# A change to a kernel

A Trainium2 kernel in raw Bass. Each change is traced through the code before it is run; then its result is given, and at the end why.

## The inputs

From the reference program:

~~~python
kernel_name = 'mk_seq_preln_d1_jaxref_r8_ea6a46'
_drawn_inputs = setup_inputs
def setup_inputs(seed: int=0):
    np.random.seed(seed)
    _w = jnp.asarray
    def _L0_attn_setup():
        import jax, jax.numpy as jnp
        import numpy as np
        NQ, NKV, HD, SW = (32, 8, 64, 64)
        QM = NQ // NKV
        def _rope_tables(L):
            inv_freq = (1.0 / 1024.0) ** jnp.linspace(0.0, 1.0, HD // 4)
            inv_freq = jnp.concatenate([inv_freq, jnp.zeros(HD // 4)])
            theta = jnp.arange(L, dtype=jnp.float32)[:, None] * inv_freq[None, :]
            return (jnp.cos(theta), jnp.sin(theta))
        def _apply_rope(x, cos, sin):
            x1, x2 = jnp.split(x, 2, axis=-1)
            return jnp.concatenate([x1 * cos + x2 * sin, -x1 * sin + x2 * cos], axis=-1)
        key = jax.random.key(seed)
        k1, k2, k3 = jax.random.split(key, 3)
        B, L, D = (1, 256, 256)
        x = jax.random.normal(k1, (B, L, D), jnp.float32)
        W_qkv = jax.random.normal(k2, (D, (NQ + 2 * NKV) * HD), jnp.float32) * 0.02
        W_out = jax.random.normal(k3, (NQ * HD, D), jnp.float32) * 0.02
        s = jnp.zeros((1, NKV, QM), jnp.float32)
        return {'x': x, 'W_qkv': W_qkv, 'W_out': W_out, 's': s}
    _L0_attn_in = _L0_attn_setup()
    def _L0_ffn_setup():
        import math
        import jax, jax.numpy as jnp
        import numpy as np
        NUM_EXPERTS = 8
        TOP_K = 2
        CAP_FACTOR = 1.25
        D_MODEL = 256
        D_HIDDEN = 1024
        B, S = (4, 256)
        key = jax.random.key(seed)
        ks = jax.random.split(key, 6)
        x = jax.random.normal(ks[0], (B, S, D_MODEL), dtype=jnp.float32)
        gating_w = jax.random.normal(ks[1], (D_MODEL, NUM_EXPERTS), dtype=jnp.float32) * (1.0 / math.sqrt(D_MODEL))
        w1 = jax.random.normal(ks[2], (NUM_EXPERTS, D_MODEL, D_HIDDEN), dtype=jnp.float32) * (1.0 / math.sqrt(D_MODEL))
        b1 = jnp.zeros((NUM_EXPERTS, D_HIDDEN), dtype=jnp.float32)
        w2 = jax.random.normal(ks[3], (NUM_EXPERTS, D_HIDDEN, D_MODEL), dtype=jnp.float32) * (1.0 / math.sqrt(D_HIDDEN))
        b2 = jnp.zeros((NUM_EXPERTS, D_MODEL), dtype=jnp.float32)
        return {'x': x, 'gating_w': gating_w, 'w1': w1, 'b1': b1, 'w2': w2, 'b2': b2}
    _L0_ffn_in = _L0_ffn_setup()
    _d = {'L0_attn_x': _L0_attn_in['x'], 'L0_attn_W_qkv': _L0_attn_in['W_qkv'], 'L0_attn_W_out': _L0_attn_in['W_out'], 'L0_attn_s': _L0_attn_in['s'], 'L0_ffn_gating_w': _L0_ffn_in['gating_w'], 'L0_ffn_w1': _L0_ffn_in['w1'], 'L0_ffn_b1': _L0_ffn_in['b1'], 'L0_ffn_w2': _L0_ffn_in['w2'], 'L0_ffn_b2': _L0_ffn_in['b2']}
    _x0 = _d['L0_attn_x']
    _d['L0_attn_x'] = jax.random.normal(jax.random.fold_in(jax.random.key(seed), 1), (4, 512, 256), dtype=_x0.dtype)
    del _x0
    return _d
def setup_inputs(seed=0):
    import zlib
    import numpy as np
    out = dict(_drawn_inputs(seed))
    spreads = {'L0_attn_s': (0.0, 0.1), 'L0_ffn_b1': (0.0, 0.1), 'L0_ffn_b2': (0.0, 0.1)}
    factors = {}
    for name, (base, spread) in spreads.items():
        noise = np.random.default_rng([zlib.crc32(name.encode()), seed]).standard_normal(out[name].shape)
        drawn = base * np.exp(spread * noise) if base else spread * noise
        out[name] = jnp.asarray(drawn.astype(out[name].dtype))
    for name, factor in factors.items():
        out[name] = (out[name] * factor).astype(out[name].dtype)
    return out
~~~

## The kernel

This version passes the check below. Parts that the changes do not touch are left out, as marked.

~~~python
from contextlib import ExitStack
import concourse.bass as bass
from concourse import mybir
from concourse.alu_op_type import AluOpType as ALU
F32 = mybir.dt.float32
F32R = mybir.dt.float32r
U32 = mybir.dt.uint32
ACT = mybir.ActivationFunctionType
AX = mybir.AxisListType.X
P = 128
B, L, D = 4, 512, 256
T = B * L
TILES = T // P
TPB = L // P
KC = D // P
NKV, QM, HD = 8, 4, 64
NQ = NKV * QM
GROUPS = B * NKV
BAND = 64
GW = QM * HD + 2 * HD
RH = HD // 4
PAIRS = QM // 2
UNITS = QM * TPB
E, HID, CAP, TOPK = 8, 1024, 640, 2
HC = HID // P
SLOTT = CAP // P
HALF = CAP // 2
EPS = 1e-5
# ... lines 29 to 33 left out
BLK = 32
QUADS = P // BLK
BLOCKS = L // BLK
KV, Q01, Q23 = 0, 1, 2
CHUNKS = 3
def moe_layer(nc, x, w_qkv, w_out, sink, gate_w, w1, b1, w2, b2, rope, out):
    ctx = ExitStack()
    with ctx:
# ... lines 42 to 44 left out
        def sem(name):
            return ctx.enter_context(nc.semaphore(name))
        def sb(name, shape, dt=F32, c=ctx):
            return c.enter_context(nc.sbuf_tensor(name, shape, dt))
        banks = [ctx.enter_context(nc.psum_tensor(f"bank{i}", [P, 512], F32)) for i in range(8)]
        FFN2 = banks[3:8]
        PV, SCORE, PROJ = banks[0:4], banks[4:7], banks[7]
# ... lines 52 to 56 left out
        LN_TILES = TILES - TPB
        x_sb = sb("x_sb", [P, TILES, D])
        identity = sb("identity", [P, P])
# ... lines 60 to 65 stand in the diff
        rstd = sb("rstd", [P, LN_TILES])
        rstd_late = sb("rstd_late", [P, LN_TILES])
        bias_late = sb("bias_late", [P, LN_TILES])
# ... lines 69 to 75 left out
        gate_cols = sb("gate_cols", [P, E])
# ... lines 77 to 95 left out
        s_const = sem("s_const")
        s_x_in = [None] + [sem(f"s_x_in{b}") for b in range(1, B)]
        s_w_in = [sem(f"s_w_in{i}") for i in range(2)]
        s_w_hi = sem("s_w_hi")
        s_w_lo = sem("s_w_lo")
# ... lines 101 to 106 left out
        s_small_in = sem("s_small_in")
# ... lines 108 to 111 left out
        s_ln = sem("s_ln")
        s_sink = sem("s_sink")
        s_denom = sem("s_denom")
# ... lines 115 to 118 left out
        s_std = sem("s_std")
        s_norm = sem("s_norm")
        s_norm_turned = sem("s_norm_turned")
        s_xT_hi = sem("s_xT_hi")
# ... lines 123 to 128 stand in the diff
        s_proj = sem("s_proj")
        s_proj_part = sem("s_proj_part")
        s_chunk_out = sem("s_chunk_out")
        s_swapped = [sem(f"s_swapped{i}") for i in range(CHUNKS)]
        s_rot = sem("s_rot")
        s_k_twice = sem("s_k_twice")
        s_v_turned = sem("s_v_turned")
        s_v_next = sem("s_v_next")
# ... lines 137 to 166 left out
        s_gate_cols = sem("s_gate_cols")
# ... lines 168 to 195 left out
        w_raw = [sb(f"w_raw{i}", [P, KC, GW], c=actx) for i in range(2)]
        w_hi = [sb(f"w_hi{i}", [P, KC, GW], F32R, c=actx) for i in range(2)]
        w_lo = [sb(f"w_lo{i}", [P, KC, GW], F32R, c=actx) for i in range(2)]
        xcur = [sb(f"xcur{i}", [P, 2, KC, L], F32R, c=actx) for i in range(2)]
        chunk_sb = [sb(f"chunk_sb{i}", [P, L], c=actx) for i in range(CHUNKS)]
        swap_sb = [sb(f"swap_sb{i}", [P, L], c=actx) for i in range(CHUNKS)]
        rope_sb = sb("rope_sb", [P, 2, L], c=actx)
# ... lines 203 to 208 left out
        v_next = sb("v_next", [P, TPB, HD], c=actx)
        qk_st = [sb(f"qk_st{i}", [P, PAIRS + 1, L], c=actx) for i in range(2)]
# ... lines 211 to 217 left out
        sink_exp = sb("sink_exp", [P, UNITS], c=actx)
# ... lines 219 to 223 left out
        ones, before = recip_wide[:, 0, 0:P], heads_sb[:, 0, 0:P]
# ... lines 225 to 260 left out
        CHUNK_OUT_AT = {-15: KV, -13: Q01, -5: Q23}
        TURN_V_AT, V_NEXT_AT = -8, -7
        ROT_AT = {2: Q23, -12: KV, -11: Q01}
        SPLIT_AT, SECOND_SPLIT_AT = -15, -10
        PV_AT, at = {}, 0
# ... lines 266 to 271 stand in the diff
        Y_FIRST_OUT_AT, Y_OUT_AT, RESIDUAL_AT = 30, 31, 38
        ODD_ORDER = (1, 0)
        LAST_RESIDUAL_AT = {29: 0, 31: 1}
# ... lines 275 to 293 left out
        TURN_X_AT, X2T_AT = {36: 0, 38: 1}, {37: 0, 39: 1}
        STATS_AT, VAR_AT = {36: 1, 37: 3, 38: 0, 39: 2}, 53
        IDS_AT = 41
# ... lines 297 to 305 stand in the diff
                                     gate_cols[:, :].unsqueeze(1).broadcast_to([P, TPB, E]), ALU.mult)
        def mark_chosen(eng):
            return eng.tensor_tensor(chosen[:, :, :], onehot[:, :, 0, :],
                                     onehot[:, :, 1, :], ALU.add)
        def weights_of(eng):
            return eng.tensor_tensor(xn2[:, :, D + 1:ROW], gates[:, :, :],
                                     top_sum[:, :].unsqueeze(2).broadcast_to([P, TPB, E]), ALU.mult)
        def pick(eng):
            return eng.tensor_tensor(picked[:, :, :, :], onehot[:, :, :, :],
# ... lines 315 to 320 stand in the diff
        LATE_RSTD_AT = {2 * UNITS + 5: 0, 7 * UNITS + 5: 1}
        LATE_PERIODS = [3, 4, 5, 6, 8, 9, 13, 14, 15, 16, 17, 22]
        LATE_NORM_AT = {p * UNITS + 2: i for i, p in enumerate(LATE_PERIODS)}
# ... lines 324 to 326 left out
        def xT_part(n, part):
            b, t = divmod(n, TPB)
            return xcur[b % 2][:, part, :, t * P:(t + 1) * P]
# ... lines 330 to 337 stand in the diff
            return PV[2] if last else PROJ
        def count_bank(last):
            return PV[3] if last else PROJ
        def chunk_cols(c):
            return slice(QM * HD, GW) if c == KV else slice((c - Q01) * P, (c - Q01) * P + P)
        block = ctx.enter_context(nc.Block())
        @block.sync
        def _(sp):
            for t in range(TPB):
                sp.dma_start(x_sb[:, t, :], x_rows[:, t, :]).then_inc(s_tile_in[t], 16)
            QW, KW = NQ * HD, NKV * HD
            w_rows = w_qkv.rearrange("(c p) n -> p c n", p=P)
            def load_w(g, j):
                if later(g - 1):
                    sp.wait_ge(s_w_lo, g - 1)
                k = g % NKV
                sp.dma_start(w_raw[j][:, :, 0:QM * HD],
                             w_rows[:, :, bass.ds(k * (QM * HD), QM * HD)]).then_inc(s_w_in[j], 16)
                sp.dma_start(w_raw[j][:, :, QM * HD:QM * HD + HD],
                             w_rows[:, :, bass.ds(k * HD + QW, HD)]).then_inc(s_w_in[j], 16)
                sp.dma_start(w_raw[j][:, :, QM * HD + HD:GW],
                             w_rows[:, :, bass.ds(k * HD + (QW + KW), HD)]).then_inc(s_w_in[j], 16)
            def swap_halves(g, c):
                q = g * CHUNKS + c
                sp.wait_ge(s_chunk_out, q + 1)
                for base in (0,) if c == KV else (0, HD):
                    for to, of in ((0, HD // 2), (HD // 2, 0)):
                        sp.dma_start(swap_sb[c][base + to:base + to + RH, :],
                                     chunk_sb[c][base + of:base + of + RH, :]).then_inc(s_swapped[c], 16)
            def k_twice(g, j):
                sp.wait_ge(s_rot, g * CHUNKS + 1)
                sp.dma_start(qk_st[j][HD:P, PAIRS, :], qk_st[j][0:HD, PAIRS, :]).then_inc(s_k_twice, 16)
            def v_out(g):
                sp.wait_ge(s_v_next, g + 1)
                if g > 0:
                    sp.wait_ge(s_v_in[(g - 1) % 2], ((g - 1) // 2 + 1) * (16 * QUADS))
                sp.dma_start(v_rows, v_next[:, :, :].rearrange("p t d -> p (t d)")).then_inc(s_v_out, 16)
            def v_in(g, j):
# ... lines 376 to 378 left out
                for a in range(QUADS):
                    sp.dma_start(v_quads[j][a * BLK:(a + 1) * BLK, :, :],
                                 v_rows.rearrange("(c j) n -> j c n", j=BLK)).then_inc(s_v_in[j], 16)
# ... lines 382 to 386 left out
            def recip_spread(g):
# ... lines 388 to 390 left out
                for p in range(PAIRS):
                    sp.dma_start(recip_wide[p * HD:(p + 1) * HD, :, :].rearrange("p a (c i) -> p a c i", i=BLK),
                                 recip_rows.rearrange("(x a c) i -> x a c i", x=1, a=QUADS)[:, :, p * 8:p * 8 + 8, :]
                                 .broadcast_to([HD, QUADS, 8, BLK])).then_inc(s_recip_in, 16)
            load_w(0, 0)
            sp.dma_start(rope_sb[:, :, :], rope).then_inc(s_small_in, 16)
            sp.dma_start(sink_all[:, :], sink.rearrange("a k m -> a (k m)").partition_broadcast(P)
# ... lines 398 to 406 stand in the diff
                sp.dma_start(out_rows[:, b * TPB:(b + 1) * TPB, :],
                             x_sb[:, b * TPB:(b + 1) * TPB, :]).then_inc(s_out_init, 16)
            for g in range(GROUPS - 1):
# ... lines 410 to 449 left out
        def _(pool):
# ... lines 451 to 456 left out
            nc.gpsimd.affine_select(out=identity[:, :], in_=identity[:, :], compare_op=ALU.not_equal, fill=1.0,
                                    base=0, pattern=[[-1, P]], channel_multiplier=1).then_inc(s_const, 1)
            for buf in swap_sb:
                nc.gpsimd.memset(buf[:, :], 0.0)
            own(nc.gpsimd.memset(x2T[:, 0:KC + 1, :], 0.0))
            nc.gpsimd.memset(x2T[:, KC, 0:1].bitcast(U32), int(NOWHERE)).then_inc(s_const, 1)
            def split(g, j, half):
# ... lines 464 to 475 stand in the diff
                                   pattern=[[-BLK, 2 * TPB - 1], [-P, QUADS], [-1, BLK]], base=P * a + (TPB - 1) * BLK,
                                   channel_multiplier=1, allow_small_or_imprecise_dtypes=True))
# ... lines 478 to 488 left out
            nc.gpsimd.tensor_copy(before_r[:, :], before[:, :]).then_inc(s_const, 1)
# ... lines 490 to 492 left out
            def rotate(g, j, c):
                q = g * CHUNKS + c
                rows = slice(0, HD) if c == KV else slice(0, P)
                pool.wait_ge(s_chunk_out, q + 1)
                pool.wait_ge(s_swapped[c], g * 32 if c == KV else g * 64 if c == Q01 else (g + 1) * 64)
                if c == KV and g > 1:
                    pool.wait_ge(s_scores, (g - 1) * UNITS)
                straight, swapped = chunk_sb[c][rows, :], swap_sb[c][rows, :]
                base = before_group + (q - Q23) * ROT_STEPS
                nc.gpsimd.tensor_tensor(straight, straight, rope_sb[rows, 0, :], ALU.mult).then_inc(s_pool, 1)
                nc.gpsimd.tensor_tensor(swapped, swapped, rope_sb[rows, 1, :], ALU.mult).then_inc(s_pool, 1)
                pool.wait_ge(s_pool, base + 2)
                if q == Q23:
                    pool.wait_ge(s_rot, Q23)
                nc.gpsimd.tensor_tensor(qk_st[j][rows, PAIRS if c == KV else c - Q01, :], straight, swapped,
                                        ALU.add).then_inc(s_rot, 1)
# ... lines 509 to 572 left out
            def add_rows(e):
# ... lines 574 to 576 left out
                for s in range(SLOTT):
                    pool.wait_ge(s_weighted, e * SLOTT + s + 1)
                    nc.gpsimd.indirect_dma_start(
                        out_tokens, bass.IndirectOffsetOnAxis(ap=slots[e % 2][:, s, D:D + 1].bitcast(U32), axis=0),
                        expert_sb[:, s, :], None, bounds_check=T - 1, oob_is_err=False,
                        compute_op=ALU.add).then_inc(s_added, 16)
# ... lines 583 to 589 left out
        def _(act):
            def square_root(part):
                nc.scalar.activation(std[:, part], var_eps[:, part], ACT.Sqrt).then_inc(s_std, 1)
            def root(n, part):
                act.wait_ge(s_var, n + 1)
                square_root(part)
            def norm_hi(n):
                act.wait_ge(s_norm_turned, n + 1)
                if n // TPB > 1:
                    act.wait_ge(s_proj, (n // TPB - 1) * NKV * CHUNKS)
                nc.scalar.activation(xT_part(n, 0), norm_bank(n)[:, 0:D].rearrange("p (c q) -> p c q", c=KC),
                                     ACT.Copy).then_inc(s_xT_hi, 1)
            def chunk_out(g, c):
                q = g * CHUNKS + c
# ... lines 604 to 619 stand in the diff
                    chunk_out(g, CHUNK_OUT_AT[n])
                if n == V_NEXT_AT:
                    v_copy(g)
                if 0 <= n < UNITS:
                    act.wait_ge(s_neg_max, g * UNITS + n + 1)
                    nc.scalar.activation(probs[(g * UNITS + n) % RING][:, :], probs[(g * UNITS + n) % RING][:, :], ACT.Exp,
                                         bias=neg_max[j][:, n:n + 1], scale=-1.0,
                                         accum_out=sums[j][:, n:n + 1]).then_inc(s_probs, 1)
                if n == Y_FIRST_OUT_AT and g < GROUPS - 1:
# ... lines 629 to 631 left out
                    nc.scalar.activation(y_sb[1][:, 1, :], PV[3][:, 0:D], ACT.Copy).then_inc(s_y_first_out, 1)
                if n == Y_OUT_AT and g < GROUPS - 1:
                    act.wait_ge(s_y, 2 * g + 2 + 1)
                    nc.scalar.activation(y_sb[1][:, 0, :], PV[1][:, 0:D], ACT.Copy).then_inc(s_y_out, 1)
                    if later(g):
                        act.wait_ge(s_residual, 2 * g)
                    for second in range(2):
                        ins = nc.scalar.activation(y_sb[0][:, second, :], PV[2 * second][:, 0:D], ACT.Copy)
                    ins.then_inc(s_y_out, 1)
                if n == SINK_AT:
                    act.wait_ge(s_sink_arg, g + 1)
# ... lines 643 to 657 stand in the diff
            def load_wo(k):
                for p in range(PAIRS):
                    act.dma_start(wo_sb[p * HD:(p + 1) * HD, 2 * k:2 * k + 2, :],
                                 w_out.rearrange("(k m d) n -> d k m n", m=QM, d=HD)[:, k, 2 * p:2 * p + 2, :]
# ... lines 662 to 675 left out
            def w2_split(e, half):
                if half == 0:
                    act.wait_ge(s_w2_in, e * 16 + 16)
                    if e == 0:
                        act.wait_ge(s_rot, GROUPS * CHUNKS)
                    if e > 1:
                        act.wait_ge(s_expert, (e - 1) * SLOTT)
                rows = slice(half * (HC // 2), (half + 1) * (HC // 2))
# ... lines 684 to 686 left out
            def act_ahead(m):
                if m == W1_IN_AT:
                    act.wait_ge(s_proj, GROUPS * CHUNKS)
# ... lines 690 to 692 left out
                if m in W1_HI_AT:
                    w1_split(0, W1_HI_AT[m])
                if m in W2_HI_AT:
# ... lines 696 to 702 stand in the diff
                    zero_rows(m // UNITS)
                if m in LATE_STD_AT:
                    root(1 + LATE_STD_AT[m], LATE_PARTS[LATE_STD_AT[m]])
                if m in LATE_NORM_AT:
# ... lines 707 to 709 left out
                    nc.scalar.activation(xn1, x_sb[:, TPB + i, :], ACT.Identity,
                                         bias=bias_late[:, i:i + 1], scale=rstd_late[:, i:i + 1]).then_inc(s_norm, 1)
# ... lines 712 to 714 left out
            def norm2(b, t):
# ... lines 716 to 719 left out
                nc.scalar.activation(xn2[:, t, 0:D], x_sb[:, b * TPB + t, :], ACT.Identity,
                                     bias=norm_bias[:, t:t + 1], scale=rstd[:, t:t + 1]).then_inc(s_norm2, 1)
            def act_route(r, b, last):
# ... lines 723 to 728 stand in the diff
                    act.wait_ge(s_zero_rows, 16 * E)
                    nc.scalar.activation(x2T[:, half * 4:half * 4 + 4, :],
                                         turned_bank(half, last)[:, :].rearrange("p (c q) -> p c q", c=4),
                                         ACT.Copy).then_inc(s_x2T, 1)
                if r in NORM2_AT and not last:
# ... lines 734 to 741 left out
                if r == WEIGHTS_AT and last:
                    norm2(b, 0)
                    act.wait_ge(s_neg_top, b + 1)
                    nc.scalar.activation(gates[:, :, :], gates[:, :, :], ACT.Exp).then_inc(s_gate_exp, 1)
# ... lines 746 to 748 left out
            act.wait_ge(s_residual, 2 * GROUPS)
            act.wait_ge(s_b1_turned, 1)
            nc.scalar.activation(b1_sb[:, :, :], PV[3][:, 0:E * HC].rearrange("p (e c) -> p e c", e=E),
                                 ACT.Copy).then_inc(s_b1, 1)
# ... lines 753 to 759 left out
            def relus(e):
                for c in range(HC):
# ... lines 762 to 765 left out
                    for half in range(2):
                        ins = nc.scalar.activation(hidden[c % 2][:, half * HALF:(half + 1) * HALF],
                                                   banks[4 + 2 * (c % 2) + half][:, 0:HALF], ACT.Relu,
                                                   bias=b1_sb[:, e, c:c + 1])
# ... lines 770 to 786 left out
        def _(dve):
# ... lines 788 to 816 left out
            def dve_step(n, g, j):
# ... lines 818 to 856 left out
                if n in LAST_RESIDUAL_AT and g == GROUPS - 1:
# ... lines 858 to 861 left out
                    nc.vector.tensor_tensor(x_sb[:, t:t + 2, :], x_sb[:, t:t + 2, :],
                                            PV[half][:, :].rearrange("p (t d) -> p t d", t=2),
                                            ALU.add).then_inc(s_residual, 1)
                    if half == 1:
                        dve.wait_ge(s_norm2, (B - 1) * TPB)
                        for a in range(TPB):
                            if a % 2 == 0:
# ... lines 869 to 897 stand in the diff
            def dve_route(r, b, last):
                def step(ins):
                    route_steps[0] += 1
                    ins.then_inc(s_route, 1)
                    dve.wait_ge(s_route, route_steps[0])
                if r in STATS_AT and not last:
# ... lines 904 to 906 left out
                    dve.wait_ge(s_residual, b * (2 * NKV) + (2 * NKV - t % 2))
# ... lines 908 to 913 left out
                if r == CENTRE_AT:
                    dve.wait_ge(s_logits, b + 1)
                    dve.wait_ge(s_mean_part, b + 1)
                    nc.vector.tensor_tensor(logits[:, :, :], logits_bank(last)[:, 0:TPB * E].rearrange("p (t e) -> p t e", e=E),
                                            mean_part[:, :, :], ALU.subtract).then_inc(s_centred, 1)
# ... lines 919 to 960 left out
                if r == PICK_AT:
                    dve.wait_ge(s_place, b + 1)
                    pick(nc.vector).then_inc(s_picked, 1)
                    if not last:
                        nc.vector.tensor_tensor(slot_base[:, :], slot_base[:, :], batch_total[:, :],
                                                ALU.add).then_inc(s_slot_base, 1)
                if r == INDICES_AT:
# ... lines 968 to 972 left out
                    nc.vector.scalar_tensor_tensor(scatter_idx[:, :].rearrange("p (t c) -> p t c", c=TOPK),
                                                   full[:, :, :], NOWHERE, slot_f[:, :, :],
                                                   ALU.mult, ALU.add).then_inc(s_routed, 1)
                if r == WEIGHTS_AT:
                    dve.wait_ge(s_gate_exp, b * TPB + (1 if last else TPB))
                    if last:
                        step(nc.vector.tensor_reduce(gate_sum[:, :], gates[:, :, :], AX, ALU.add))
                        step(nc.vector.tensor_tensor(mean_part[:, :, :], gates[:, :, :], chosen[:, :, :].bitcast(F32), ALU.mult))
                        step(nc.vector.tensor_reduce(top_sum[:, :], mean_part[:, :, :], AX, ALU.add))
                    step(nc.vector.scalar_tensor_tensor(top_sum[:, :], gate_sum[:, :], 1e-8, top_sum[:, :], ALU.mult, ALU.add))
                    nc.vector.reciprocal(top_sum[:, :], top_sum[:, :]).then_inc(s_top_inv, 1)
                    if later(b):
# ... lines 985 to 1004 stand in the diff
                    i = LATE_STATS_AT[m]
                    dve.wait_ge(s_x_in[1 + i // TPB], 16)
                    ln(nc.vector.bn_stats(stats[:, i, :], x_sb[:, TPB + i, :]))
                    ln(nc.vector.bn_aggr(mean_var[:, i, :], stats[:, i, :]))
                if m in LATE_VAR_AT:
                    var_of(LATE_PARTS[LATE_VAR_AT[m]])
                if m in LATE_RSTD_AT:
                    i = LATE_RSTD_AT[m]
                    part = LATE_PARTS[i]
# ... lines 1014 to 1016 left out
                    nc.vector.tensor_copy(rstd_late[:, part], rstd[:, part]).then_inc(s_late, 1)
            all_periods(dve, dve_step, dve_route, dve_ahead)
            def slots_split(e):
                for c in range(3):
                    n0, n1 = c * 512, min(KC * CAP, c * 512 + 512)
                    dve.wait_ge(s_slots_hi, e * 3 + (c + 1))
                    nc.vector.tensor_tensor(slots_lo[:, n0:n1], banks[c][:, 0:n1 - n0],
                                            slots_hi[:, n0:n1].bitcast(F32), ALU.subtract).then_inc(s_slots_lo, 1)
            def hidden_split(e):
                if later(e):
                    dve.wait_ge(s_expert, e * SLOTT)
                for c in range(HC):
# ... lines 1029 to 1032 left out
                    nc.vector.tensor_tensor(hidden_lo[:, c, :], hidden[c % 2][:, :],
                                            hidden_hi[:, c, :].bitcast(F32), ALU.subtract).then_inc(s_hidden_lo, 1)
            def rows_out(e):
                if later(e):
                    dve.wait_ge(s_added, e * SLOTT * 16)
                for s in range(SLOTT):
                    dve.wait_ge(s_expert, e * SLOTT + (s + 1))
                    nc.vector.tensor_tensor(expert_sb[:, s, :], FFN2[s][:, 0:D],
                                            b2_sb[:, e, :], ALU.add).then_inc(s_expert_sb, 1)
# ... lines 1042 to 1049 left out
        def _(pe):
            start_ahead(pe, "pe")
            pe.wait_ge(s_const, 2)
            def turn_norm(n):
                pe.wait_ge(s_norm, n + 1)
                for kc in range(KC):
                    ins = nc.tensor.transpose(norm_bank(n)[:, kc * P:(kc + 1) * P],
                                              xn2[:, n, kc * P:(kc + 1) * P] if n < TPB else xn1[:, kc * P:(kc + 1) * P],
                                              identity[:, :])
                ins.then_inc(s_norm_turned, 1)
            def pe_ahead(m):
                if m in LATE_TURN_AT:
                    pe.wait_ge(s_chunk_out, (m // UNITS + 1) * CHUNKS + Q01 + 1)
# ... lines 1063 to 1076 stand in the diff
                if second:
                    pe.wait_ge(s_proj_part, g * 2)
                else:
                    pe.wait_ge(s_w_lo, g + 1)
                    pe.wait_ge(s_xT_lo, (g // NKV + 1) * TPB)
                    pe.wait_ge(s_chunk_out, g * CHUNKS)
                    if g > 2:
                        pe.wait_ge(s_y_first_out, g - 2)
                for kc in range(KC):
                    for m, (part, w) in enumerate([(0, w_hi[j]), (1, w_hi[j]), (0, w_lo[j])]):
                        for p in range(2):
                            c, rows = (KV, Q01)[(p + second) % 2], slice(p * HD, (p + 1) * HD)
                            ins = nc.tensor.matmul(chunk_bank(c)[:, :], w[rows, kc, chunk_cols(c)],
                                                   xcur[g // NKV % 2][rows, part, kc, :],
                                                   start=(second == 0 and kc == 0 and m == 0),
                                                   stop=(second == 1 and kc == KC - 1 and m == 2))
# ... lines 1093 to 1099 stand in the diff
                    pe.wait_ge(s_centred, g // NKV)
                if g % NKV == 5 and g > NKV:
                    pe.wait_ge(s_place, g // NKV)
# ... lines 1103 to 1115 stand in the diff
                    U = g * UNITS + n
                    if n == 0:
                        pe.wait_ge(s_rot, g * CHUNKS + Q01 + 1)
                        pe.wait_ge(s_k_twice, g * 16 + 16)
                    if n == UNITS // 2:
                        pe.wait_ge(s_rot, g * CHUNKS + Q23 + 1)
                    if later(U - 1):
                        pe.wait_ge(s_neg_max, U - 1)
                    for hh in range(2):
                        half = slice(hh * HD, (hh + 1) * HD)
                        nc.tensor.matmul(SCORE[SCORE_OF[n // 2][hh]][:, :], qk_st[j][half, h // 2, t * P:(t + 1) * P],
                                         qk_st[j][half, PAIRS, :], start=True, stop=True).then_inc(s_scores, 1)
# ... lines 1128 to 1134 stand in the diff
                        if later(2 * g):
                            pe.wait_ge(s_y_out, 2 * g)
                        if g + 2 < GROUPS:
                            pe.wait_ge(s_chunk_out, (g + 2) * CHUNKS + KV + 1)
                    for blk in PV_AT[n]:
                        c, d = divmod(blk, TPB)
                        for a in range(QUADS):
                            rows = slice(a * BLK, (a + 1) * BLK)
                            for p in range(PAIRS):
                                ins = nc.tensor.matmul(PV[a][p * HD:(p + 1) * HD, 0:2 * P],
                                                       v_quads[j][rows, d, c * HD:(c + 1) * HD],
                                                       probs_t[j][rows, blk, p * 2 * P:(p + 1) * 2 * P],
# ... lines 1147 to 1152 stand in the diff
                    project(g, j, PROJ_AT[n])
                if n in Y_AT:
                    half = Y_AT[n]
                    pe.wait_ge(s_heads, 2 * g + (half if g == GROUPS - 1 else 1) + 1 + 1)
                    if g < NKV and half == 0:
                        pe.wait_ge(s_wo_in[g % 2], (g // 2 + 1) * (16 * PAIRS))
# ... lines 1159 to 1165 left out
                    else:
                        if half == 1:
                            pe.wait_ge(s_y_part, 2 * g + 2)
                        for second in (half, 1 - half):
                            for h in range(2):
                                for p in range(PAIRS):
                                    a, rows = 2 * second + (p + half) % 2, slice(p * HD, (p + 1) * HD)
                                    ins = nc.tensor.matmul(
                                        PV[a][:, 0:D], heads_sb[rows, a, h * P:(h + 1) * P],
                                        wo_sb[rows, (g % NKV) * 2 + h, :],
                                        start=(half == 0 and h == 0), stop=(half == 1 and h == 1))
                                    if h == 1 and half == 0 and second == 1:
                                        ins.then_inc(s_y_part, 1)
                                    if h == 1 and half == 1:
# ... lines 1180 to 1197 stand in the diff
                    if last:
                        pe.wait_ge(s_heads, 2 * GROUPS + 1)
                    else:
                        pe.wait_ge(s_chunk_out, (b * NKV + NKV + 3) * CHUNKS + Q01 + 1)
                    if half == 1 and not last:
                        pe.wait_ge(s_x2T, 2 * b + 1)
                    pe.wait_ge(s_residual, b * (2 * NKV) + (2 * NKV - 1 + half if last else 2 * NKV))
# ... lines 1205 to 1210 left out
                if r == LOGITS_AT:
                    if last:
                        pe.wait_ge(s_heads, 2 * GROUPS + 1)
                    else:
                        pe.wait_ge(s_chunk_out, (b * NKV + NKV + 4) * CHUNKS + Q01 + 1)
# ... lines 1216 to 1222 left out
                if r == COUNT_AT:
                    pe.wait_ge(s_chosen, b + 1)
                    if last:
                        pe.wait_ge(s_heads, 2 * GROUPS + 1)
                    else:
                        pe.wait_ge(s_chunk_out, (b * NKV + NKV + 5) * CHUNKS + Q01 + 1)
# ... lines 1229 to 1235 left out
                    if not last:
                        ins = nc.tensor.matmul(count_bank(last)[:, TPB * E:2 * TPB * E].rearrange("p (t e) -> p t e", e=E),
                                               ones_r[:, :], chosen[:, :, :], start=True, stop=True)
                    ins.then_inc(s_prefix, 1)
            all_periods(pe, pe_step, pe_route, pe_ahead)
            pe.wait_ge(s_bias_in, 32)
# ... lines 1242 to 1248 stand in the diff
                    pe.wait_ge(s_slots_lo, e * 3)
                    pe.wait_ge(s_hidden, e * HC)
                for m in range(KC * SLOTT):
                    kc, s = divmod(m, SLOTT)
# ... lines 1253 to 1323 left out
~~~

## The check

Each version is built for the chip and then run in the instruction-level simulator with its race detector on. The run must end, and the outputs must be finite and agree with the reference within bounds. A version can fail by a data race, a semaphore race, a deadlock, NaN or inf, wrong values, a read of memory that it has not written, or a refusal by the build. The simulator fills memory that was never written with NaN and refuses most reads of bytes that still belong to an earlier tile.

## Change 1, to the kernel above

~~~diff
--- before.py
+++ after.py
@@ -60,6 +60,7 @@
         stats = sb("stats", [P, LN_TILES, 6])
         mean_var = sb("mean_var", [P, LN_TILES, 2])
         var_eps = sb("var_eps", [P, LN_TILES])
+        eps_col = sb("eps_col", [P, 1])
         std = sb("std", [P, LN_TILES])
         rstd0 = sb("rstd0", [P, LN_TILES])
         newton = sb("newton", [P, LN_TILES])
@@ -123,6 +124,8 @@
         s_xT_lo = sem("s_xT_lo")
         s_late = sem("s_late")
         s_turn = sem("s_turn")
+        s_eps = sem("s_eps")
+        s_w_first = sem("s_w_first")
         s_ahead = sem("s_ahead")
         s_mask = sem("s_mask")
         s_tile_in = [sem(f"s_tile_in{t}") for t in range(TPB)]
@@ -266,6 +269,7 @@
         for n, blocks in [(20, 5), (22, 5), (24, 6)]:
             PV_AT[n] = range(at, at + blocks)
             at += blocks
+        WARM_AT = (4, 6, 12, 14)
         SINK_AT, DENOM_AT, RECIP_AT = 15, 16, 17
         HEADS_AT = 25
         Y_AT = {28: 0, 30: 1}
@@ -297,9 +301,9 @@
         LOGITS_AT, MEAN_PART_AT, STD_AT, CENTRE_AT = 52, 53, 53, 54
         TOP_AT, INDEX_AT = 56, 57
         ONEHOT_AT, COUNT_AT, RSTD_AT, PLACE_AT = 69, 70, 70, 71
-        NORM2_AT, GATE_EXP_AT = {84: 0, 86: 1, 101: 2, 103: 3}, {85: (0, 1), 87: (2, 3)}
-        PICK_AT, INDICES_AT, WEIGHTS_AT = 85, 86, 101
-        SCATTER_AT = {105: (0, 1), 115: (2, 3, 4, 5), 121: (6, 7)}
+        NORM2_AT, GATE_EXP_AT = {84: 0, 85: 1, 87: 2, 88: 3}, {71: (0, 1), 73: (2, 3)}
+        PICK_AT, INDICES_AT, WEIGHTS_AT = 85, 86, 86
+        SCATTER_AT = {99: (0, 1), 105: (2, 3), 115: (4, 5), 121: (6, 7)}
         ROUTE_STEPS = 122
         def mean_part_of(eng):
             return eng.tensor_tensor(mean_part[:, :, :], mean_var[:, 0:TPB, 0].unsqueeze(2).broadcast_to([P, TPB, E]),
@@ -315,6 +319,7 @@
                                      prefix[:, :, :].unsqueeze(2).broadcast_to([P, TPB, TOPK, E]), ALU.mult)
         LATE_STATS_AT = {10: 0, 13: 1, UNITS + 3: 2, UNITS + 4: 3}
         LATE_STATS_AT |= {(2 + i // 2) * UNITS + 6 + i % 2: TPB + i for i in range(2 * TPB)}
+        GATE_COLS_AT = 7
         LATE_PARTS = [slice(0, TPB), slice(TPB, LN_TILES)]
         LATE_VAR_AT = {UNITS + 5: 0, 6 * UNITS + 5: 1}
         LATE_STD_AT = {UNITS + 5: 0, 6 * UNITS + 7: 1}
@@ -330,8 +335,10 @@
         NORM_BANKS = banks[0:4]
         def norm_bank(n):
             return NORM_BANKS[n] if n < TPB else PROJ
-        def chunk_bank(c):
-            return PV[3] if c == KV else PROJ
+        def chunk_bank(c, g=1):
+            return PV[3] if c == KV else PV[1] if c == Q23 and g == 0 else PROJ
+        def turned_v_bank(g):
+            return PV[0] if g == 0 else PROJ
         def turned_bank(half, last):
             return PV[2 + half] if last else PROJ
         def logits_bank(last):
@@ -398,9 +405,9 @@
                          .rearrange("p a n -> p (a n)")).then_inc(s_sink_in, 16)
             sp.dma_start(gate_sb[:, :, :], gate_w.rearrange("(c p) e -> p c e", p=P)).then_inc(s_gate_in, 16)
             load_w(1, 1)
+            swap_halves(0, Q23)
             v_out(0)
             v_in(0, 0)
-            swap_halves(0, Q23)
             load_w(2, 0)
             def out_init(b):
                 sp.wait_ge(s_residual, (b + 1) * 2 * NKV)
@@ -464,12 +471,18 @@
                 pool.wait_ge(s_w_in[j], half * 48 + 48)
                 if later(g - 1):
                     pool.wait_ge(s_proj, (g - 1) * CHUNKS)
-                nc.gpsimd.tensor_copy(w_hi[j][:, :, :], w_raw[j][:, :, :]).then_inc(s_w_hi, 1)
+                if g > 1:
+                    nc.gpsimd.tensor_copy(w_hi[j][:, :, :], w_raw[j][:, :, :]).then_inc(s_w_hi, 1)
                 pool.wait_ge(s_w_hi, g + 1)
                 if g == 0:
                     pool.wait_ge(s_norm, TPB)
-                nc.gpsimd.tensor_tensor(w_lo[j][:, :, :], w_raw[j][:, :, :], w_hi[j][:, :, :].bitcast(F32),
-                                        ALU.subtract).then_inc(s_w_lo, 1)
+                    for c in (KV, Q01, Q23):
+                        nc.gpsimd.tensor_tensor(w_lo[j][:, :, chunk_cols(c)], w_raw[j][:, :, chunk_cols(c)],
+                                                w_hi[j][:, :, chunk_cols(c)].bitcast(F32),
+                                                ALU.subtract).then_inc(s_w_lo if c == Q23 else s_w_first, 1)
+                else:
+                    nc.gpsimd.tensor_tensor(w_lo[j][:, :, :], w_raw[j][:, :, :], w_hi[j][:, :, :].bitcast(F32),
+                                            ALU.subtract).then_inc(s_w_lo, 1)
             pool.wait_ge(s_const, 2)
             for a in range(QUADS):
                 own(nc.gpsimd.iota(mask[a * BLK:(a + 1) * BLK, :].rearrange("p (t c j) -> p t c j", c=QUADS, j=BLK),
@@ -604,16 +617,16 @@
                 act.wait_ge(s_proj, q + 1 if g == 0 or c == Q23 else g * CHUNKS + 2)
                 if g > 0:
                     act.wait_ge(s_rot, q - CHUNKS + 1)
-                if c == Q23:
+                if c == Q23 and g > 0:
                     act.wait_ge(s_v_turned, g + 1)
                 nc.scalar.activation(chunk_sb[c][:, :].rearrange("p (c a i) -> p a c i", a=QUADS, i=BLK),
-                                     chunk_bank(c)[:, :].rearrange("p (a c i) -> p a c i", a=QUADS, i=BLK),
+                                     chunk_bank(c, g)[:, :].rearrange("p (a c i) -> p a c i", a=QUADS, i=BLK),
                                      ACT.Copy).then_inc(s_chunk_out, 1)
             def v_copy(g):
                 act.wait_ge(s_v_turned, g + 1)
                 if g > 0:
                     act.wait_ge(s_v_out, g * 16)
-                nc.scalar.activation(v_next[:, :, :], PROJ[:, 0:TPB * HD].rearrange("p (c d) -> p c d", d=HD),
+                nc.scalar.activation(v_next[:, :, :], turned_v_bank(g)[:, 0:TPB * HD].rearrange("p (c d) -> p c d", d=HD),
                                      ACT.Copy).then_inc(s_v_next, 1)
             def act_step(n, g, j):
                 if n in CHUNK_OUT_AT:
@@ -643,15 +656,32 @@
                     if later(g):
                         act.wait_ge(s_denom, g)
                     nc.scalar.activation(sink_exp[:, :], sink_arg[:, :], ACT.Exp).then_inc(s_sink_exp, 1)
-            root(0, slice(0, TPB))
+            def w_high(j):
+                act.wait_ge(s_w_in[j], 48)
+                nc.scalar.activation(w_hi[j][:, :, :], w_raw[j][:, :, :], ACT.Copy).then_inc(s_w_hi, 1)
+            def spread(rows):
+                return rows.rearrange("p (c a i) -> p a c i", a=QUADS, i=BLK)
+            def taken(rows):
+                return rows.rearrange("p (a c i) -> p a c i", a=QUADS, i=BLK)
+            act.wait_ge(s_ln, 2 * TPB)
+            act.wait_ge(s_eps, 1)
+            nc.scalar.activation(std[:, 0:TPB], mean_var[:, 0:TPB, 1], ACT.Sqrt, bias=eps_col[:, 0:1]).then_inc(s_std, 1)
+            w_high(0)
+            act.wait_ge(s_const, 2)
+            nc.scalar.activation(sink_exp[:, 0:1], identity[:, 0:1], ACT.Exp)
             for n in range(TPB):
                 norm_hi(n)
-            act.wait_ge(s_const, 1)
-            nc.scalar.activation(sink_exp[:, 0:1], identity[:, 0:1], ACT.Exp)
-            chunk_out(0, KV)
-            chunk_out(0, Q01)
+            w_high(1)
+            act.wait_ge(s_proj, KV + 1)
+            nc.scalar.activation(spread(chunk_sb[KV][HD:P, :]), taken(PV[3][HD:P, :]), ACT.Copy).then_inc(s_chunk_out, 1)
+            act.wait_ge(s_proj, Q01 + 1)
+            for h in (0, HD):
+                for to, of in ((h, h + HD // 2), (h + HD // 2, h)):
+                    ins = nc.scalar.activation(spread(swap_sb[Q01][to:to + HD // 2, :]), taken(PROJ[of:of + HD // 2, :]),
+                                               ACT.Copy)
+            ins.then_inc(s_chunk_out, 1)
+            chunk_out(0, Q23)
             v_copy(0)
-            chunk_out(0, Q23)
             def load_x(b):
                 act.dma_start(x_sb[:, b * TPB:(b + 1) * TPB, :],
                              x_rows[:, b * TPB:(b + 1) * TPB, :]).then_inc(s_x_in[b], 16)
@@ -696,7 +726,7 @@
                     w2_split(0, W2_HI_AT[m])
                 if m in X_LOAD_AT:
                     load_x(X_LOAD_AT[m])
-                if m < NKV * UNITS and m % UNITS == 8:
+                if m < NKV * UNITS and m % UNITS == 9:
                     load_wo(m // UNITS)
                 if m < E * UNITS and m % UNITS == 13:
                     act.wait_ge(s_const, 2)
@@ -723,6 +753,9 @@
                 if r == (X2T_LAST + 1 if last else STD_AT):
                     act.wait_ge(s_var, b + 4)
                     square_root(slice(0, TPB))
+                    if last:
+                        act.wait_ge(s_denom, GROUPS)
+                        nc.scalar.activation(sink_exp[:, 0:1], identity[:, 0:1], ACT.Exp)
                 if r in X2T_AT:
                     half = X2T_AT[r]
                     act.wait_ge(s_x_turned, b * 2 + half + 1)
@@ -869,29 +902,40 @@
                                 dve.wait_ge(s_residual, 2 * g + a // 2 + 1)
                             ln(nc.vector.bn_stats(stats[:, a, :], x_sb[:, (B - 1) * TPB + a, :]))
                             ln(nc.vector.bn_aggr(mean_var[:, a, :], stats[:, a, :]))
+            nc.vector.memset(eps_col[:, :], EPS).then_inc(s_eps, 1)
             nc.vector.memset(recip[:, :], 0.0)
             layernorm(0, 0, TPB)
             for n in range(TPB):
                 normalise(n, n)
             for n in range(TPB):
                 norm_lo(n)
-            def rotate(c):
-                rows = slice(0, HD) if c == KV else slice(0, P)
-                dve.wait_ge(s_chunk_out, c + 1)
-                chunk, turned = chunk_sb[c], swap_sb[c]
-                for h in range(0, rows.stop, HD):
-                    for to, of in ((h, h + HD // 2), (h + HD // 2, h)):
-                        ins = nc.vector.tensor_tensor(turned[to:to + HD // 2, :], chunk[of:of + HD // 2, :],
-                                                      rope_sb[of:of + HD // 2, 1, :], ALU.mult)
-                ins.then_inc(s_turn, 1)
-                dve.wait_ge(s_turn, 2 * c + 1)
-                nc.vector.tensor_tensor(chunk[rows, :], chunk[rows, :], rope_sb[rows, 0, :], ALU.mult).then_inc(s_turn, 1)
-                dve.wait_ge(s_turn, 2 * c + 2)
-                if c == KV:
-                    nc.vector.tensor_tensor(qk_st[0][HD:P, PAIRS, :], chunk[rows, :], turned[rows, :],
-                                            ALU.subtract).then_inc(s_k_twice, 16)
-                nc.vector.tensor_tensor(qk_st[0][rows, PAIRS if c == KV else c - Q01, :], chunk[rows, :],
-                                        turned[rows, :], ALU.subtract).then_inc(s_rot, 1)
+            def spread(rows):
+                return rows.rearrange("p (c a i) -> p a c i", a=QUADS, i=BLK)
+            def times_cos(c, rows):
+                return nc.vector.tensor_tensor(spread(chunk_sb[c][rows, :]),
+                                               chunk_bank(c)[rows, :].rearrange("p (a c i) -> p a c i", a=QUADS, i=BLK),
+                                               spread(rope_sb[rows, 0, :]), ALU.mult).then_inc(s_turn, 1)
+            def rotate_k():
+                rows = slice(0, HD)
+                dve.wait_ge(s_proj, KV + 1)
+                dve.wait_ge(s_const, 2)
+                for to, of in ((0, HD // 2), (HD // 2, 0)):
+                    nc.vector.tensor_tensor(spread(swap_sb[KV][to:to + HD // 2, :]),
+                                            PV[3][of:of + HD // 2, :].rearrange("p (a c i) -> p a c i", a=QUADS, i=BLK),
+                                            spread(rope_sb[of:of + HD // 2, 1, :]), ALU.mult).then_inc(s_turn, 1)
+                times_cos(KV, rows)
+                dve.wait_ge(s_turn, 3)
+                nc.vector.tensor_tensor(qk_st[0][HD:P, PAIRS, :], chunk_sb[KV][rows, :], swap_sb[KV][rows, :],
+                                        ALU.subtract).then_inc(s_k_twice, 16)
+                nc.vector.tensor_tensor(qk_st[0][rows, PAIRS, :], chunk_sb[KV][rows, :], swap_sb[KV][rows, :],
+                                        ALU.subtract).then_inc(s_rot, 1)
+            def rotate_q():
+                dve.wait_ge(s_chunk_out, Q01 + 1)
+                times_cos(Q01, slice(0, P))
+                nc.vector.tensor_tensor(swap_sb[Q01][:, :], swap_sb[Q01][:, :], rope_sb[:, 1, :], ALU.mult).then_inc(s_turn, 1)
+                dve.wait_ge(s_turn, 5)
+                nc.vector.tensor_tensor(qk_st[0][:, 0, :], chunk_sb[Q01][:, :], swap_sb[Q01][:, :],
+                                        ALU.add).then_inc(s_rot, 1)
             dve.wait_ge(s_sink_in, 16)
             nc.vector.tensor_scalar(sink_neg[:, :], sink_all[:, :], -1.0, None, ALU.mult).then_inc(s_sink, 1)
             dve.wait_ge(s_sink, 1)
@@ -985,20 +1029,20 @@
                         dve.wait_ge(s_scattered, b * (16 * TPB * TOPK))
                     dve.wait_ge(s_top_inv, b + 1)
                     weights_of(nc.vector).then_inc(s_weights, 1)
+            dve.wait_ge(s_small_in, 16)
+            rotate_k()
+            rotate_q()
             dve.wait_ge(s_ahead, 1)
             nc.vector.tensor_scalar(mask_ge[:, :], mask[:, :], 0.0, MASKED, ALU.is_ge, ALU.mult).then_inc(s_mask, 1)
             dve.wait_ge(s_mask, 1)
             nc.vector.scalar_tensor_tensor(mask[:, :], mask[:, :], float(BAND), mask_ge[:, :],
                                            ALU.is_lt, ALU.mult).then_inc(s_mask, 1)
-            dve.wait_ge(s_small_in, 16)
-            dve.wait_ge(s_const, 2)
-            rotate(KV)
-            rotate(Q01)
-            dve.wait_ge(s_gate_cols, 1)
-            nc.vector.tensor_copy(gate_cols[:, :], PV[2][:, 0:E])
             dve.wait_ge(s_mask, 2)
             dve.wait_ge(s_const, 3)
             def dve_ahead(m):
+                if m == GATE_COLS_AT:
+                    dve.wait_ge(s_gate_cols, 1)
+                    nc.vector.tensor_copy(gate_cols[:, :], PV[2][:, 0:E])
                 if m in LATE_LO_AT:
                     norm_lo(TPB + LATE_LO_AT[m])
                 if m in LATE_STATS_AT:
@@ -1063,14 +1107,14 @@
                     turn_norm(TPB + LATE_TURN_AT[m])
             def project(g, j, c):
                 q = g * CHUNKS + c
-                if c == KV:
-                    pe.wait_ge(s_w_lo, g + 1)
-                    pe.wait_ge(s_xT_lo, (g // NKV + 1) * TPB)
-                if c == Q23:
+                if g == 0:
+                    pe.wait_ge(s_w_lo if c == Q23 else s_w_first, 1 if c == Q23 else c + 1)
+                    pe.wait_ge(s_xT_lo, TPB)
+                else:
                     pe.wait_ge(s_v_next, g + 1)
                 for kc in range(KC):
                     for m, (part, w) in enumerate([(0, w_hi[j]), (1, w_hi[j]), (0, w_lo[j])]):
-                        ins = nc.tensor.matmul(chunk_bank(c)[:, :], w[:, kc, chunk_cols(c)], xcur[g // NKV % 2][:, part, kc, :],
+                        ins = nc.tensor.matmul(chunk_bank(c, g)[:, :], w[:, kc, chunk_cols(c)], xcur[g // NKV % 2][:, part, kc, :],
                                                start=(kc == 0 and m == 0), stop=(kc == KC - 1 and m == 2))
                 ins.then_inc(s_proj, 1)
             def project_pair(g, j, second):
@@ -1093,7 +1137,7 @@
                             if kc == KC - 1 and m == 2:
                                 ins.then_inc((s_proj_part, s_proj)[second], 1)
             def turn_v(g):
-                pe.wait_ge(s_chunk_out, g * CHUNKS + Q01 + 1)
+                pe.wait_ge(s_chunk_out, g * CHUNKS + (Q01 if g > 0 else KV) + 1)
                 if g % NKV == 3 and g > NKV:
                     pe.wait_ge(s_x2T, 2 * (g // NKV))
                 if g % NKV == 4 and g > NKV:
@@ -1103,13 +1147,13 @@
                 if g - 1 in LATE_PERIODS:
                     pe.wait_ge(s_xT_lo, TPB + LATE_PERIODS.index(g - 1) + 1)
                 for c in range(TPB):
-                    ins = nc.tensor.transpose(PROJ[:, c * HD:(c + 1) * HD],
+                    ins = nc.tensor.transpose(turned_v_bank(g)[:, c * HD:(c + 1) * HD],
                                               chunk_sb[KV][HD:P, c * P:(c + 1) * P],
                                               identity[HD:P, HD:P])
                 ins.then_inc(s_v_turned, 1)
-            def keep_warm(count):
+            def keep_warm(count, bank, with_rows):
                 for _ in range(count):
-                    nc.tensor.matmul(PROJ[:, :], identity[:, :], x_sb[:, 0:2, :], start=True, stop=True)
+                    nc.tensor.matmul(bank[:, :], identity[:, :], with_rows, start=True, stop=True)
             def pe_step(n, g, j):
                 if 0 <= n < UNITS and n % 2 == 0:
                     h, t = head_tile(n)
@@ -1128,7 +1172,7 @@
                 if n in PV_AT:
                     if PV_AT[n][0] == 0 and g == GROUPS - 1:
                         pe.wait_ge(s_chunk_out, GROUPS * CHUNKS)
-                        keep_warm(2)
+                        keep_warm(2, PROJ, x_sb[:, 0:2, :])
                     if PV_AT[n][0] == 0:
                         pe.wait_ge(s_turned, g * (UNITS // 2) + UNITS // 2)
                         pe.wait_ge(s_v_in[j], (g // 2) * (16 * QUADS) + 16 * QUADS)
@@ -1147,6 +1191,9 @@
                                                        start=(blk == 0), stop=(blk == BLOCKS - 1))
                     if blk == BLOCKS - 1:
                         ins.then_inc(s_pv, 1)
+                if g == 0 and n in WARM_AT:
+                    pe.wait_ge(s_v_next, 1)
+                    keep_warm(1, PV[0], x_sb[:, 0:2, :])
                 if n in PROJ_PAIR_AT:
                     project_pair(g, j, PROJ_PAIR_AT[n])
                 if n in PROJ_AT:
@@ -1180,18 +1227,18 @@
                                         ins.then_inc((s_y, s_y_high)[second], 1)
                 if n == TURN_V_AT:
                     turn_v(g)
+            keep_warm(3, SCORE[0], swap_sb[0][:, :])
             for n in range(TPB):
                 turn_norm(n)
-            project(0, 0, KV)
-            project(0, 0, Q01)
-            turn_v(0)
-            project(0, 0, Q23)
+            for c in (KV, Q01, Q23):
+                project(0, 0, c)
             pe.wait_ge(s_gate_in, 16)
             pe.wait_ge(s_const, 3)
             pe.wait_ge(s_xT_lo, TPB)
             for kc in range(KC):
                 ins = nc.tensor.matmul(PV[2][:, 0:E], ones[:, :], gate_sb[:, kc, :], start=(kc == 0), stop=(kc == KC - 1))
             ins.then_inc(s_gate_cols, 1)
+            turn_v(0)
             def pe_route(r, b, last):
                 if r in TURN_X_AT:
                     half = TURN_X_AT[r]
@@ -1242,7 +1289,7 @@
             pe.wait_ge(s_place, B)
             nc.tensor.transpose(PV[3][:, 0:E * HC], b1_rows[:, :], identity[0:E * HC, 0:E * HC]).then_inc(s_b1_turned, 1)
             pe.wait_ge(s_scattered, 16 * TILES * TOPK)
-            keep_warm(2)
+            keep_warm(2, PROJ, x_sb[:, 0:2, :])
             def turn_slots(e):
                 pe.wait_ge(s_slots_in[e % 2], (e // 2) * 16 + 16)
                 if later(e):
~~~

### Trace

1. Hunks in order.
 - Adds `eps_col` [P,1] and the semaphores `s_eps` and `s_w_first`.
 - Adds `WARM_AT`.
 - Moves `NORM2_AT`, `GATE_EXP_AT`, `WEIGHTS_AT` and `SCATTER_AT`; adds `GATE_COLS_AT`.
 - For group 0, `chunk_bank(Q23)` becomes PV[1] and the turned V goes to PV[0].
 - SP issues `swap_halves(0, Q23)` before `v_out(0)`.
 - Pool drops the `w_hi` copy for g = 0 and 1, and makes `w_lo` of group 0 in three parts.
 - ACT gains a biased Sqrt, `w_high`, a half copy of KV and a swapped copy of Q01; `load_wo` goes to step 9; one dummy Exp moves and one is added.
 - DVE gets `rotate_k` and `rotate_q`, reading PSUM; the gate copy goes to m = 7.
 - PE gets `keep_warm` with a bank, new waits in `project`, and `turn_v(0)` last.

2. Sqrt. Does `s_ln >= 8` cover four tiles? The visible `ln(bn_stats)`, `ln(bn_aggr)` pairs give two increments a tile, so 4 tiles give 8. The body of `layernorm` is left out. `eps_col` is written by the DVE memset with `s_eps`, and ACT waits on it. The later Newton steps still wait on `s_std`. A [P,1] SBUF bias is legal.

3. Weights. ACT waits `s_w_in[j] >= 48` (three DMAs of 16), then `s_w_hi` goes to 1 and 2. Pool waits `s_w_hi, g + 1` before the subtract. For g = 2 Pool writes `w_hi[0]` after `s_proj >= 3`, and its increment to 3 follows its own g = 1 wait for 2, so two writers of the semaphore are ordered. `load_w(2, 0)` waits `s_w_lo >= 1`, which follows `w_high(0)`. PE takes `s_w_first` 1, 2, then `s_w_lo` 1; Pool issues the parts as KV, Q01, Q23. Closed.

4. Start-up cycle? ACT: `s_ln`, `w_high(0)`, `s_const >= 2`. Pool raises `s_const` to 2 before any split. `norm_hi` needs PE turns, which need `s_norm` from DVE, which needs `s_std`, given first. `w_high(1)` needs only SP's early `load_w(1, 1)`. PE's gate matmul needs `s_const` 3; Pool reaches it before `split(0)`, whose waits include `s_w_hi` 1 and `s_norm` 4. `turn_v(0)` needs `s_chunk_out` 1, then `v_copy(0)`. SP waits `s_chunk_out` 3, then `s_v_next` 1, the order in which ACT gives them. No cycle in the printed lines.

5. Warm-up read. `swap_sb[0]` is zeroed by Pool between the two `s_const` increments, and PE waits for 2. SCORE[0] is bank 4, unused then. `rotate_k` overwrites `swap_sb[KV]` only after `s_proj >= 1`, later on PE. No NaN and no race.

6. Banks. The norm banks 0 to 3 are free once `s_xT_lo >= 4`, which PE awaits before each project. PV[3] KV: ACT reads partitions 64 to 127, DVE 0 to 63. The PSUM page of the Trainium skill puts collisions at bank × 32-partition quadrant, so these halves may run together. PROJ: ACT reads it in four swap copies, and DVE reads it after `s_chunk_out >= 2`, on the last copy. `chunk_out(0, Q23)` reads PV[1] meanwhile. The gate uses PV[2] and the turned V PV[0]: all distinct.

7. Does the next PE write of PV[3] and PROJ follow the DVE reads? `project_pair(1, ...)` waits `s_w_lo` 2 and `s_chunk_out` 3. The latter is ACT's and does not cover DVE. What covers it is `pe.wait_ge(s_rot, g * CHUNKS + Q01 + 1)` = 2 in group 0's n == 0 step, raised after both DVE reads. `PROJ_PAIR_AT` and `all_periods` are left out. The `s_y_first_out, g - 2` wait (copy at 30 of group g-3, i.e. -18) and the chunk out at -15 suggest the pair begins near n = -16, the same m = 0 as that score. If group 0's step is emitted first, it is ordered; the reverse order would leave a race. This stays open on unseen lines.

8. Values. Before, K was `chunk*cos - turned` with `turned[to] = chunk[of]*rope[of,1]`; `rotate_k` computes the same from PSUM with both sides in the (a c i) view. `rotate_q` takes plainly swapped rows, multiplies by `rope[:,1]` and adds, which is Pool's form. ACT swaps 32 rows a half where the DMA swaps RH = 16. Do the extra rows harm? Their frequency is zero, so the sine is 0 and the product leaves 0 in `swap_sb` for later groups. `s_turn`: 2 + 1 = 3, then 4 and 5; the waits are 3 and 5. Operands start at 0, 32, 64 or 96, and the DVE products that read PSUM have one PSUM and one SBUF input. Legal.

9. Reuse in group 1. ACT's `chunk_out(1, KV)` waits `s_rot >= 1`, and Q01 waits 2, so `chunk_sb` is free; SP's swaps follow those outs. `chunk_sb[KV][64:128]` was read by `turn_v(0)`, and ACT passed `s_v_turned` 1. `s_k_twice` gets 16 from DVE, as before.

10. Gate copy at m = 7 reads PV[2]; the first PV write there is group 0's n = 20. PE's n = 14 score waits `s_neg_max >= 13`; DVE raises those units around steps well past 7. Ordered. `gate_cols` is used at r of about 53. The warm matmuls at 4, 6, 12, 14 write PV[0] after `s_v_next >= 1`, before n = 20 restarts it. Group 0's Q23 in PV[1] was read before `s_chunk_out` 3, and the PV step waits for 7.

11. Routing moves. Gate Exps at 71 and 73 follow TOP at 56 and precede WEIGHTS at 86, whose wait is `b * TPB + TPB`. `weights_of` writes columns D+1 and up, after `s_scattered` of the batch before; `norm2` writes 0:D. Scatters from 99 follow all norms (88) and weights (86). All eight pairs remain. For the last batch ACT and DVE share step 86: ACT Exp raises `s_gate_exp`, DVE waits for it. Whether `gates` serves as scratch between 57 and 84 lies in unseen lines.

12. Dummy Exp at the end writes `sink_exp` after `s_denom >= GROUPS`, long since raised. Whether another tensor already shares those bytes is not printed. `load_wo` at step 9 still precedes the Y matmul at 28.

13. Nothing printed fails. The riskiest access is the DVE read of PROJ in `times_cos(Q01, ...)`, closed by PE's `s_rot >= 2` at group 0's first score, provided that precedes `project_pair(1, ...)`. A pass is expected; the leftover risk is a data race there or in a hidden alias.

Verdict before the run: it passes the check (chance of passing: 73 in 100).

### Result

The version passed the check. It also gave the right result on a Trainium2 chip.

## Why change 1 passed

A near version failed with a data race:

~~~text
PsumBankConflict: PSUM bank conflict (core 0): Activation READ(bank3) and the earlier DVE READ(bank3) both use PSUM bank 3, partitions 32-63, and nothing orders them: the earlier instruction is DVE instruction #26 and engine Activation is only synchronized with DVE instructions through #24.
Prior Instruction I-5245 : DVE TensorTensor wait:S[s_proj]>=1 out=[dt.float32@chunk_sb0_set:[[512, 64], [32, 4], [128, 4], [1, 32]]] in=[dt.float32@bank3_set:[[512, 64], [1, 512]], dt.float32@rope_sb_set:[[1024, 64], [32, 4], [128, 4], [1, 32]]] op=AluOpType.mult  update:S[s_turn]++1
[cut]
~~~

From that version to this one (the hunks that bear on the fault; 2 others are left out):

~~~diff
--- before.py
+++ after.py
@@ -665,11 +664,4 @@
             def taken(rows):
                 return rows.rearrange("p (a c i) -> p a c i", a=QUADS, i=BLK)
-            def shifted_out(c):
-                act.wait_ge(s_proj, c + 1)
-                for h in (0,) if c == KV else (0, HD):
-                    for to, of in ((h, h + HD // 2), (h + HD // 2, h)):
-                        ins = nc.scalar.activation(spread(swap_sb[c][to:to + HD // 2, :]),
-                                                   taken(chunk_bank(c, 0)[of:of + HD // 2, :]), ACT.Copy)
-                return ins
             act.wait_ge(s_ln, 2 * TPB)
             act.wait_ge(s_eps, 1)
@@ -681,8 +673,12 @@
                 norm_hi(n)
             w_high(1)
-            shifted_out(KV).then_inc(s_shifted, 1)
-            nc.scalar.activation(spread(chunk_sb[KV][HD:P, :]), taken(chunk_bank(KV)[HD:P, :]),
-                                 ACT.Copy).then_inc(s_chunk_out, 1)
-            shifted_out(Q01).then_inc(s_chunk_out, 1)
+            act.wait_ge(s_proj, KV + 1)
+            nc.scalar.activation(spread(chunk_sb[KV][HD:P, :]), taken(PV[3][HD:P, :]), ACT.Copy).then_inc(s_chunk_out, 1)
+            act.wait_ge(s_proj, Q01 + 1)
+            for h in (0, HD):
+                for to, of in ((h, h + HD // 2), (h + HD // 2, h)):
+                    ins = nc.scalar.activation(spread(swap_sb[Q01][to:to + HD // 2, :]), taken(PROJ[of:of + HD // 2, :]),
+                                               ACT.Copy)
+            ins.then_inc(s_chunk_out, 1)
             chunk_out(0, Q23)
             v_copy(0)
@@ -914,21 +910,30 @@
             for n in range(TPB):
                 norm_lo(n)
-            def rotate(c):
-                rows = slice(0, HD) if c == KV else slice(0, P)
-                chunk, swapped = chunk_sb[c][rows, :], swap_sb[c][rows, :]
-                dve.wait_ge(s_proj, c + 1)
-                nc.vector.tensor_tensor(chunk.rearrange("p (c a i) -> p a c i", a=QUADS, i=BLK),
-                                        chunk_bank(c)[rows, :].rearrange("p (a c i) -> p a c i", a=QUADS, i=BLK),
-                                        rope_sb[rows, 0, :].rearrange("p (c a i) -> p a c i", a=QUADS, i=BLK),
-                                        ALU.mult).then_inc(s_turn, 1)
-                if c == KV:
-                    dve.wait_ge(s_shifted, 1)
-                else:
-                    dve.wait_ge(s_chunk_out, Q01 + 1)
-                nc.vector.tensor_tensor(swapped, swapped, rope_sb[rows, 1, :], ALU.mult).then_inc(s_turn, 1)
-                dve.wait_ge(s_turn, 2 * c + 2)
-                if c == KV:
-                    nc.vector.tensor_tensor(qk_st[0][HD:P, PAIRS, :], chunk, swapped, ALU.add).then_inc(s_k_twice, 16)
-                nc.vector.tensor_tensor(qk_st[0][rows, PAIRS if c == KV else c - Q01, :], chunk, swapped,
+            def spread(rows):
+                return rows.rearrange("p (c a i) -> p a c i", a=QUADS, i=BLK)
+            def times_cos(c, rows):
+                return nc.vector.tensor_tensor(spread(chunk_sb[c][rows, :]),
+                                               chunk_bank(c)[rows, :].rearrange("p (a c i) -> p a c i", a=QUADS, i=BLK),
+                                               spread(rope_sb[rows, 0, :]), ALU.mult).then_inc(s_turn, 1)
+            def rotate_k():
+                rows = slice(0, HD)
+                dve.wait_ge(s_proj, KV + 1)
+                dve.wait_ge(s_const, 2)
+                for to, of in ((0, HD // 2), (HD // 2, 0)):
+                    nc.vector.tensor_tensor(spread(swap_sb[KV][to:to + HD // 2, :]),
+                                            PV[3][of:of + HD // 2, :].rearrange("p (a c i) -> p a c i", a=QUADS, i=BLK),
+                                            spread(rope_sb[of:of + HD // 2, 1, :]), ALU.mult).then_inc(s_turn, 1)
+                times_cos(KV, rows)
+                dve.wait_ge(s_turn, 3)
+                nc.vector.tensor_tensor(qk_st[0][HD:P, PAIRS, :], chunk_sb[KV][rows, :], swap_sb[KV][rows, :],
+                                        ALU.subtract).then_inc(s_k_twice, 16)
+                nc.vector.tensor_tensor(qk_st[0][rows, PAIRS, :], chunk_sb[KV][rows, :], swap_sb[KV][rows, :],
+                                        ALU.subtract).then_inc(s_rot, 1)
+            def rotate_q():
+                dve.wait_ge(s_chunk_out, Q01 + 1)
+                times_cos(Q01, slice(0, P))
+                nc.vector.tensor_tensor(swap_sb[Q01][:, :], swap_sb[Q01][:, :], rope_sb[:, 1, :], ALU.mult).then_inc(s_turn, 1)
+                dve.wait_ge(s_turn, 5)
+                nc.vector.tensor_tensor(qk_st[0][:, 0, :], chunk_sb[Q01][:, :], swap_sb[Q01][:, :],
                                         ALU.add).then_inc(s_rot, 1)
             dve.wait_ge(s_sink_in, 16)
~~~

The place most easily broken is K's readout from PV[3]. ACT and DVE both start on `s_proj` at least 1, with nothing ordering one after the other. ACT now reads only `taken(PV[3][HD:P, :])`, partitions 64-127. The DVE reads in `rotate_k` cover partitions 0-63: two swapped 32-row reads, then `times_cos(KV, rows)`. The Trainium skill's PSUM page states the deciding rule: two engines collide on the same bank and 32-partition quadrant, reads against reads included. Different quadrants of one bank may run together.

In the near version, `shifted_out(KV)` made ACT read partitions 32-63 and then 0-31 of the same bank. DVE multiplied all 64 rows by the cosine after the same `s_proj` wait; its `s_shifted` wait came only after that read. The message names this pair: an Activation READ and DVE `TensorTensor` I-5245 with `wait:S[s_proj]>=1`, both on bank3, partitions 32-63. The passing version moves K's half swap to DVE, so one engine owns quadrants 0 and 1.

For Q01 both engines read all of PROJ, but DVE first waits for `s_chunk_out` at least `Q01 + 1` = 2, raised by ACT's last swap copy. The near version had no such order there: DVE read PROJ on `s_proj` alone and waited for `s_chunk_out` only afterwards, likely a second conflict, not run past the first.

The trace in hindsight. Step 6 decided it: KV is split at partition 64, and PROJ is ordered by `s_chunk_out` 2. 

Step 7 guessed where `project_pair(1, ...)` stands in group 0; its schedule is left out. The pass settles that doubt for the simulator's check. Other steps also leaned on unseen lines: 2 (the `layernorm` body), 4 (Pool's path to `s_const` 3), 8 (the rope table's layout), 10 (when DVE raises `s_neg_max`), 11 (use of `gates` as scratch) and 12 (aliases of `sink_exp`). Step 13 ranked PROJ as the riskiest read, while the near version's reported conflict was in PV[3], which step 6 had already closed.

To carry over. When a PSUM readout is divided between ACT and DVE behind the same matmul semaphore, list each instruction's bank and 32-partition quadrants, including source rows of a swap, and require a wait wherever the two engines share one, even if both only read.
